# Reordering the start of the expert stage: layer-norm copies split from row squares, bias parts split from the temperature, and early projection and distance matmuls moved

A Trainium2 kernel in raw Bass, reviewed for correctness before it was run.

## The reference

~~~python
import numpy as np
import jax
import jax.numpy as jnp
def _softmax(x, axis=-1):
    return jax.nn.softmax(x, axis=axis)
def _gelu(x):
    return jax.nn.gelu(x, approximate=True)
def _silu(x):
    return jax.nn.silu(x)
def _sigmoid(x):
    return jax.nn.sigmoid(x)
def _layernorm(x, axis=-1, eps=1e-05):
    m = jnp.mean(x, axis=axis, keepdims=True)
    v = jnp.var(x, axis=axis, keepdims=True)
    return (x - m) / jnp.sqrt(v + eps)
def _scatter_add(tgt, idx, src, axis=0):
    return tgt.at[idx].add(src)
def _segment_sum(src, seg, n):
    return jax.ops.segment_sum(src, seg, n)
kernel_name = 'mk_xattn_ffn_d1_seqx_r2_00abdd'
def setup_inputs(seed: int=0):
    np.random.seed(seed)
    _w = jnp.asarray
    def _rec_inputs():
        import jax
        import jax.numpy as jnp
        _rk = jax.random.key(seed)
        x = -0.0002928 + 1 * jax.random.normal(jax.random.fold_in(_rk, 1), (8, 224, 512), jnp.float32)
        _lenS = 224 - jax.random.randint(jax.random.fold_in(_rk, 7), (8,), 0, max(1, 224 // 4) + 1, jnp.int32)
        _lenS2 = 750 - jax.random.randint(jax.random.fold_in(_rk, 8), (8,), 0, max(1, 750 // 4) + 1, jnp.int32)
        _ctx_1024P = jax.random.normal(jax.random.fold_in(_rk, 11), (8, 16, 512), jnp.float32)
        _ctx_1024c = jax.random.dirichlet(jax.random.fold_in(_rk, 511), 0.3 * jnp.ones((16,), jnp.float32), (8, 750))
        _ctx_1024t = jnp.einsum('bsk,bkd->bsd', _ctx_1024c, _ctx_1024P)
        _ctx_1024t = _ctx_1024t * jax.lax.rsqrt(jnp.mean(jnp.square(_ctx_1024t)) + 1e-12) * 0.953939
        ctx_1024 = -1.39393e-06 + 0.999914 * (_ctx_1024t + 0.3 * jax.random.normal(jax.random.fold_in(_rk, 611), (8, 750, 512), jnp.float32))
        fside_1xSxS2_0 = 0.000675642 + 1.00031 * jax.random.normal(jax.random.fold_in(_rk, 12), (1, 224, 750), jnp.float32)
        _validS = jnp.arange(224)[None, :] < _lenS[:, None]
        _validS2 = jnp.arange(750)[None, :] < _lenS2[:, None]
        _causal = jnp.tril(jnp.ones((224, 224), dtype=bool))
        mask_BxS2_bk0 = jnp.logical_not(jnp.broadcast_to(_validS2[:, :], (8, 750)))
        return (x, ctx_1024, fside_1xSxS2_0, mask_BxS2_bk0)
    x, ctx_1024, fside_1xSxS2_0, mask_BxS2_bk0 = _rec_inputs()
    def _L0_xattn_setup():
        import jax, jax.numpy as jnp
        import numpy as np
        EMBED_DIM = 512
        NUM_HEADS = 16
        HEAD_DIM = EMBED_DIM // NUM_HEADS
        SCALING = float(HEAD_DIM * 1.0) ** (-0.5)
        NEG_INF = float(np.finfo(np.float32).min)
        key = jax.random.key(seed)
        ks = jax.random.split(key, 8)
        B, T, S, E = (2, 1024, 1024, EMBED_DIM)
        return {'query': jax.random.normal(ks[0], (B, T, E), jnp.float32), 'key': jax.random.normal(ks[1], (B, S, E), jnp.float32), 'value': jax.random.normal(ks[2], (B, S, E), jnp.float32), 'attn_bias': jax.random.normal(ks[3], (1, T, S), jnp.float32), 'key_padding_mask': jax.random.randint(ks[4], (B, S), 0, 2).astype(bool), 'in_proj_w': jax.random.normal(ks[5], (3 * E, E), jnp.float32) * E ** (-0.5), 'in_proj_b': jnp.zeros((3 * E,), jnp.float32), 'out_proj_w': jax.random.normal(ks[6], (E, E), jnp.float32) * E ** (-0.5), 'out_proj_b': jnp.zeros((E,), jnp.float32)}
    _L0_xattn_all = _L0_xattn_setup()
    _L0_xattn_in = {k: v for k, v in _L0_xattn_all.items() if k in ('in_proj_w', 'in_proj_b', 'out_proj_w', 'out_proj_b')}
    del _L0_xattn_all
    def _L0_ffn_setup():
        import jax, jax.numpy as jnp
        import numpy as np
        IN_DIM, OUT_DIM, N_PROTO, RANK = (512, 512, 32, 16)
        key = jax.random.key(seed)
        ks = jax.random.split(key, 5)
        x = jax.random.normal(ks[0], (2, 2048, IN_DIM), dtype=jnp.float32)
        prototypes = jax.random.normal(ks[1], (N_PROTO, IN_DIM), dtype=jnp.float32) * 0.02
        B = jax.random.normal(ks[2], (N_PROTO, RANK, IN_DIM), dtype=jnp.float32) * 0.02
        A = jax.random.normal(ks[3], (N_PROTO, OUT_DIM, RANK), dtype=jnp.float32) * 0.02
        bias = jnp.zeros((N_PROTO, OUT_DIM), dtype=jnp.float32)
        temp = jnp.asarray(1.0, dtype=jnp.float32)
        return {'x': x, 'prototypes': prototypes, 'B': B, 'A': A, 'bias': bias, 'temp': temp}
    _L0_ffn_all = _L0_ffn_setup()
    _L0_ffn_in = {k: v for k, v in _L0_ffn_all.items() if k in ('prototypes', 'B', 'A', 'bias', 'temp')}
    del _L0_ffn_all
    return {'x': x, 'ctx_1024': ctx_1024, 'fside_1xSxS2_0': fside_1xSxS2_0, 'mask_BxS2_bk0': mask_BxS2_bk0, 'L0_xattn_in_proj_w': _L0_xattn_in['in_proj_w'], 'L0_xattn_in_proj_b': _L0_xattn_in['in_proj_b'], 'L0_xattn_out_proj_w': _L0_xattn_in['out_proj_w'], 'L0_xattn_out_proj_b': _L0_xattn_in['out_proj_b'], 'L0_ffn_prototypes': _L0_ffn_in['prototypes'], 'L0_ffn_B': _L0_ffn_in['B'], 'L0_ffn_A': _L0_ffn_in['A'], 'L0_ffn_bias': _L0_ffn_in['bias'], 'L0_ffn_temp': _L0_ffn_in['temp']}
def reference(x, ctx_1024, fside_1xSxS2_0, mask_BxS2_bk0, L0_xattn_in_proj_w, L0_xattn_in_proj_b, L0_xattn_out_proj_w, L0_xattn_out_proj_b, L0_ffn_prototypes, L0_ffn_B, L0_ffn_A, L0_ffn_bias, L0_ffn_temp):
    import jax
    import jax.numpy as jnp
    def _L0_xattn_ref(query, key, value, attn_bias, key_padding_mask, in_proj_w, in_proj_b, out_proj_w, out_proj_b):
        import jax, jax.numpy as jnp
        import numpy as np
        EMBED_DIM = 512
        NUM_HEADS = 16
        HEAD_DIM = EMBED_DIM // NUM_HEADS
        SCALING = float(HEAD_DIM * 1.0) ** (-0.5)
        NEG_INF = float(np.finfo(np.float32).min)
        B, T, E = query.shape
        S = key.shape[1]
        H, D = (NUM_HEADS, HEAD_DIM)
        w_q, w_k, w_v = (in_proj_w[:E], in_proj_w[E:2 * E], in_proj_w[2 * E:])
        b_q, b_k, b_v = (in_proj_b[:E], in_proj_b[E:2 * E], in_proj_b[2 * E:])
        q = (query @ w_q.T + b_q).reshape(B, T, H, D)
        k = (key @ w_k.T + b_k).reshape(B, S, H, D)
        v = (value @ w_v.T + b_v).reshape(B, S, H, D)
        scores = jnp.einsum('bthd,bshd->bhts', q * SCALING, k)
        scores = scores + attn_bias[None]
        scores = jnp.where(key_padding_mask[:, None, None, :], NEG_INF, scores)
        attn = jax.nn.softmax(scores, axis=-1)
        out = jnp.einsum('bhts,bshd->bthd', attn, v).reshape(B, T, E)
        return out @ out_proj_w.T + out_proj_b
    def _L0_ffn_ref(x, prototypes, B, A, bias, temp):
        import jax, jax.numpy as jnp
        import numpy as np
        IN_DIM, OUT_DIM, N_PROTO, RANK = (512, 512, 32, 16)
        lead = x.shape[:-1]
        xf = x.reshape(-1, IN_DIM)
        x2 = jnp.sum(xf * xf, axis=1, keepdims=True)
        p2 = jnp.sum(prototypes * prototypes, axis=1)
        d2 = x2 + p2[None, :] - 2.0 * (xf @ prototypes.T)
        dists = jnp.sqrt(jnp.maximum(d2, 0.0))
        t = jnp.maximum(jnp.abs(temp), 0.1)
        w = jax.nn.softmax(-dists / t, axis=1)
        topw, topi = jax.lax.top_k(w, 2)
        topw = topw / jnp.sum(topw, axis=1, keepdims=True)
        out = jnp.zeros((xf.shape[0], OUT_DIM), dtype=xf.dtype)
        for tslot in range(2):
            idx = topi[:, tslot]
            wt = topw[:, tslot:tslot + 1]
            h = jnp.einsum('nri,ni->nr', B[idx], xf)
            y = jnp.einsum('nor,nr->no', A[idx], h) + bias[idx]
            out = out + wt * y
        return out.reshape(*lead, OUT_DIM)
    x = x + _L0_xattn_ref(_layernorm(x, axis=-1), ctx_1024, ctx_1024, fside_1xSxS2_0, mask_BxS2_bk0, L0_xattn_in_proj_w, L0_xattn_in_proj_b, L0_xattn_out_proj_w, L0_xattn_out_proj_b)
    x = x + _L0_ffn_ref(_layernorm(x, axis=-1), L0_ffn_prototypes, L0_ffn_B, L0_ffn_A, L0_ffn_bias, L0_ffn_temp)
    return x
_drawn_inputs = setup_inputs
def setup_inputs(seed=0):
    import zlib
    import numpy as np
    out = dict(_drawn_inputs(seed))
    spreads = {'L0_xattn_in_proj_b': (0.0, 0.1),
     'L0_xattn_out_proj_b': (0.0, 0.1),
     'L0_ffn_bias': (0.0, 0.1)}
    factors = {}
    for name, (base, spread) in spreads.items():
        noise = np.random.default_rng([zlib.crc32(name.encode()), seed]).standard_normal(out[name].shape)
        drawn = base * np.exp(spread * noise) if base else spread * noise
        out[name] = jnp.asarray(drawn.astype(out[name].dtype))
    for name, factor in factors.items():
        out[name] = (out[name] * factor).astype(out[name].dtype)
    return out
~~~

## The kernel before

This version passed the check below.

Parts that the change does not touch are left out, as marked.

~~~python
import itertools
import numpy as np
from contextlib import ExitStack
import concourse.bass as bass
from concourse import mybir
F32 = mybir.dt.float32
F32R = mybir.dt.float32r
U8 = mybir.dt.uint8
ALU = mybir.AluOpType
ACT = mybir.ActivationFunctionType
AX = mybir.AxisListType
P = 128
B, T, E = 8, 224, 512
S = 750
H, D = 16, 32
NP, RK = 32, 16
KT = E // P
HG = P // D
NG = H // HG
TC = 2
TW = T // TC
ST = 6
SW = S // ST
SH = (376, 374)
SO = (0, 376)
UG = HG * TC
UB = H * TC
SCALE = float(D) ** -0.5
EPS = 1e-5
FMAX = float(np.finfo(np.float32).max)
# ... lines 31 to 56 left out
HC = 376
HALF_AT = (0, S - HC)
K_AT = (0, 2)
PB = H
PAIRS = B * PB
BANKS = ST // 2
SLOTS = 6
CHUNKS_AT = (10, 11, 13, 14, PB, PB + 1, PB + 2, PB + 4, PB + 5, PB + 6, PB + 8, PB + 9)
EARLY = 3
OUT_PAIRS = ((4, 6, 7), (8, 10, 11), (12, 14, 15))
OUT_CUTS = (0, 1, 2, 5, 7, 8, 8)
SPLITS_AT = {2: 0, 5: 1, 9: 2, 13: 3}
BIASES_AT = {3: 0, 7: 1, 11: 2, 14: 3}
ATTENDED_AT = {1: 0, 4: 1, 8: 2, 12: 3}
BT = ST // 2
PIECES = (0.1, 0.28, 0.45, 0.6, 0.72)
SUM_SHARE = 0.25
MASKED = 2.0 ** 127
BIAS_MAX = 2.0 ** 126
KEYS, VALUES, QUERIES = "keys", "values", "queries"
KEY_TILES = [(KEYS, i) for i in range(2 * NG)]
VALUE_TILES = [(VALUES, s) for s in range(ST)]
QUERY_TILES = [(QUERIES, j) for j in range(NG // 2)]
FIRST_TILES = KEY_TILES + QUERY_TILES + VALUE_TILES
NEXT_TILES = [tile for half in range(2) for pair in itertools.zip_longest(
# ... lines 82 to 84 left out
NT = len(FIRST_TILES)
HALF_A_TILES = (2 * NG + NG // 2 + 3, 2 * NG)
STEPS = {KEYS: 3 * KT, VALUES: 3 * KT, QUERIES: 6 * KT}
WEIGHT = {KEYS: 171, VALUES: 231, QUERIES: 110}
X_AT = (3, 4)
# ... lines 90 to 112 left out
CUTS = [None] + [step_shares(b) for b in range(1, B)]
# ... lines 114 to 131 left out
class Shared:
    def __init__(self, nc, ctx):
        def sb(name, shape, dt=F32):
            return ctx.enter_context(nc.sbuf_tensor(name, shape, dt))
# ... lines 136 to 143 left out
        self.v_first = sb("v_first", [P, ST, E])
        self.x1_first = cut(self.v_first, 0, [TW, EARLY * TC, E])
        self.at_hi = sb("at_hi", [P, KT, T], F32R)
        self.at_lo = sb("at_lo", [P, KT, T], F32R)
        self.xb = sb("xb", [TW, TC, E])
        self.at_loaded = ctx.enter_context(nc.semaphore("at_loaded"))
        self.xr_loaded = ctx.enter_context(nc.semaphore("xr_loaded"))
        self.bo_loaded = ctx.enter_context(nc.semaphore("bo_loaded"))
        self.at_hi_ready = ctx.enter_context(nc.semaphore("at_hi_ready"))
        self.at_ready = ctx.enter_context(nc.semaphore("at_ready"))
        self.xb_ready = ctx.enter_context(nc.semaphore("xb_ready"))
        self.o_ready = ctx.enter_context(nc.semaphore("o_ready"))
        self.x1_ready = ctx.enter_context(nc.semaphore("x1_ready"))
        self.y2_ready = ctx.enter_context(nc.semaphore("y2_ready"))
        self.attn_stored = [ctx.enter_context(nc.semaphore(f"attn_stored{p}")) for p in range(2)]
# ... lines 159 to 161 left out
def split_attended(eng, sh, part, at_loaded, loads, b, passed):
# ... lines 163 to 166 left out
    eng.wait_ge(sh.at_hi_ready, b + 1)
    eng.tensor_tensor(lo[:, :, :], sh.at_in, hi[:, :, :].bitcast(F32), ALU.subtract).then_inc(sh.at_ready, 1)
def add_output_bias(eng, sh, bo_row, xr_loaded, loads):
    eng.wait_ge(xr_loaded, 16 * loads)
# ... lines 171 to 173 left out
def weave(nc, x, ctx_t, bias, bias_t, mask, w_in_t, b_in, bv, b_out, scratch, attn_t, w_dram, sh):
    with ExitStack() as ctx:
        def sb(name, shape, dt=F32):
            return ctx.enter_context(nc.sbuf_tensor(name, shape, dt))
        def sem(name):
            return ctx.enter_context(nc.semaphore(name))
        def ps(name, shape):
            return ctx.enter_context(nc.psum_tensor(name, shape, F32))
# ... lines 182 to 184 left out
        NBLK = 3
        MROW = NBLK * D
# ... lines 187 to 310 left out
        def _(eng):
# ... lines 312 to 335 left out
            def load_keys(n, half):
                b, g = divmod(n, NG)
                p = n % 2
                heads = slice(2 * half, 2 * half + 2)
                rows = slice(g * P + 2 * half * D, g * P + (2 * half + 2) * D)
                landed = kq_loaded[p][half]
                if n >= 2:
# ... lines 343 to 354 left out
                for j in range(NBLK):
                    eng.dma_start(k_st[p][j * D:(j + 1) * D, heads, :].bitcast(F32),
                                  scratch["k"][b, (0, 1, 0)[j], rows, :]
                                  .rearrange("(r d) s -> d r s", d=D)).then_inc(landed, 16)
                    eng.dma_start(q_st[p][j * D:(j + 1) * D, heads, :].bitcast(F32),
                                  scratch["q"][b, (0, 0, 1)[j], rows, :]
                                  .rearrange("(r d) t -> d r t", d=D)).then_inc(landed, 16)
            def store_attn(n):
# ... lines 363 to 437 left out
        def _(eng):
# ... lines 439 to 454 left out
            def split(b, f, k):
# ... lines 456 to 460 left out
                eng.wait_ge(ctx_hi_done[f], KT * b + k + 1)
                eng.tensor_tensor(ctx_lo[f][:, k, :], src, ctx_hi[f][:, k, :].bitcast(F32), ALU.subtract)\
                   .then_inc(ctx_ready[f], 1)
            def split_tile(b, n):
                kind, i = tiles_of(b)[n]
                parts = part_count(b, n)
                if kind == KEYS:
# ... lines 468 to 474 left out
                    eng.tensor_tensor(k_lo[r][:, 0:SH[f]], k_full[r][:, 0:SH[f]], k_hi[r][:, 0:SH[f]].bitcast(F32),
                                      ALU.subtract).then_inc(k_ready, 1)
                if kind == QUERIES:
                    r, before = query_staging(b, i)
# ... lines 479 to 483 left out
                    eng.tensor_tensor(q_lo[r][:, :, :], q_full[:, :, :], q_hi[r][:, :, :].bitcast(F32),
                                      ALU.subtract).then_inc(q_ready, 1)
            def load_weights(i):
                j, k = divmod(i, KT)
# ... lines 488 to 490 left out
            def split_weights(i):
# ... lines 492 to 495 left out
                eng.wait_ge(wf_hi_done, i + 1)
                eng.tensor_tensor(w_lo[j][:, k, :], wf_stage[i % 2], w_hi[j][:, k, :].bitcast(F32), ALU.subtract)\
                   .then_inc(wf_lo_done, 1)
            def root(b):
# ... lines 500 to 707 left out
        def _(eng):
            def low_tile(b, n):
                kind, i = tiles_of(b)[n]
                src = acc[n % 2]
                if kind == KEYS:
# ... lines 713 to 715 left out
                    nc.vector.scalar_tensor_tensor(
                        k_lo[r][:, 0:SH[f]], src[:, 0:SH[f]], bias_col[:, NG + g:NG + g + 1],
                        k_hi[r][:, 0:SH[f]].bitcast(F32), ALU.add, ALU.subtract).then_inc(k_ready, 1)
                elif kind == QUERIES:
                    r, before = query_staging(b, i)
                    eng.wait_ge(q_hi_ready, NG * b + 2 * i + 2)
                    for m in range(2):
                        g = 2 * i + m
                        last = nc.vector.scalar_tensor_tensor(
                            q_lo[r][:, m, :], src[:, m * T:(m + 1) * T], nbq[:, g:g + 1],
                            q_hi[r][:, m, :].bitcast(F32), ALU.add, ALU.subtract)
                    last.then_inc(q_ready, 1)
            def low_x(b, c, src):
                eng.wait_ge(xt_hi_ready, TC * b + c + 1)
                nc.vector.tensor_tensor(xt_lo[:, :, c * TW:(c + 1) * TW],
                                        src[:, 0:KT * TW].rearrange("p (k t) -> p k t", k=KT),
                                        xt_hi[:, :, c * TW:(c + 1) * TW].bitcast(F32), ALU.subtract)\
                    .then_inc(xt_ready, 1)
            def x_stats(b, c):
# ... lines 735 to 752 left out
            def normalise_rows():
                eng.wait_ge(newton_step, 4 * B + 4)
                eng.wait_ge(wf_lo_done, len(w_dram) * KT)
                for c in range(TC):
                    last = nc.vector.tensor_scalar(sh.y2[:, c, :], sh.x1_first[:, c, :], mv[:, c, 0:1],
                                                   nwt[:, 3, c:c + 1], ALU.subtract, ALU.mult)
                last.then_inc(sh.y2_ready, 1)
            def newton(b):
# ... lines 761 to 769 left out
            def normalise(b, c):
                eng.wait_ge(newton_step, 4 * b + 4)
                nc.vector.tensor_scalar(x_in[:, c, :], x_in[:, c, :], mv[:, c, 0:1], nwt[:, 3, c:c + 1],
                                        ALU.subtract, ALU.mult).then_inc(xn_ready, 1)
            def low_queries(k):
                eng.wait_ge(wq_hi_ready, k + 1)
                nc.vector.scalar_tensor_tensor(w_lo[0][:, k, :], w_stage[0][:, k, :], -SCALE,
                                               w_hi[0][:, k, :].bitcast(F32), ALU.mult, ALU.subtract)\
                    .then_inc(wq_ready, 1)
            def low_values(k):
                eng.wait_ge(wv_hi_ready, k + 1)
                nc.vector.tensor_tensor(w_lo[2][:, k, :], w_stage[2][:, k, :], w_hi[2][:, k, :].bitcast(F32),
                                        ALU.subtract).then_inc(wv_ready, 1)
            def negate_bias(c):
                eng.wait_ge(bias_loaded, 16)
# ... lines 785 to 806 left out
            def keep_signs():
                eng.wait_ge(masked_ps_ready, 1)
                nc.vector.tensor_scalar(neg_keep[:, :], out_ps[0:SW, 0:B], 1.0, None, ALU.subtract)\
                    .then_inc(keep_ready, 1)
            def negate_mean(b):
# ... lines 812 to 823 left out
            for k in range(KT):
                eng.wait_ge(wk_hi_ready, k + 1)
                nc.vector.tensor_tensor(w_lo[1][:, k, :], w_stage[1][:, k, :], w_hi[1][:, k, :].bitcast(F32),
                                        ALU.subtract).then_inc(wk_ready, 1)
                eng.wait_ge(ctx_hi_done[0], k + 1)
                nc.vector.tensor_tensor(ctx_lo[0][:, k, :], ctx_raw[:, k, :], ctx_hi[0][:, k, :].bitcast(F32),
                                        ALU.subtract).then_inc(ctx_ready[0], 1)
            eng.wait_ge(bias_col_loaded, 16)
            nc.vector.tensor_scalar(nbq[:, :], bias_col[:, 0:NG], -SCALE, None, ALU.mult).then_inc(nbq_ready, 1)
            eng.wait_ge(nbq_ready, 1)
            for n in range(NT):
# ... lines 835 to 845 left out
                if n < 2:
                    for k in range(2 * n, 2 * n + 2):
                        eng.wait_ge(ctx_hi_done[1], k + 1)
                        nc.vector.tensor_tensor(ctx_lo[1][:, k, :], ctx_raw_b[:, k, :],
                                                ctx_hi[1][:, k, :].bitcast(F32), ALU.subtract)\
                            .then_inc(ctx_ready[1], 1)
                if n == 2:
# ... lines 853 to 921 left out
        def _(eng):
# ... lines 923 to 925 left out
            PASSES = ((0, 0), (0, 1), (1, 0))
            def project_steps(b, m0, m1):
                first = 0
                for n, (kind, i) in enumerate(tiles_of(b)):
# ... lines 930 to 963 left out
                    first = end
            def project_out(n, m0, m1):
                for m in range(m0, m1):
                    c, r = divmod(m, 3 * NG)
# ... lines 968 to 1061 left out
            for q in range(PAIRS + 2):
# ... lines 1063 to 1066 left out
                def beside(i):
                    project_steps(b + 1, m[i], m[i + 1])
                    for batch, step in out:
                        project_out(batch, step + OUT_CUTS[i], step + OUT_CUTS[i + 1])
                beside(0)
                if q < PAIRS:
# ... lines 1073 to 1099 left out
def finish(nc, x, attn_t, b_out, protos, protos_t, f_bias, temp, out, sh):
    with ExitStack() as ctx:
        def sb(name, shape, dt=F32):
            return ctx.enter_context(nc.sbuf_tensor(name, shape, dt))
        def sem(name):
            return ctx.enter_context(nc.semaphore(name))
        def ps(name, shape):
            return ctx.enter_context(nc.psum_tensor(name, shape, F32))
        PM = P // RK
        MT = NP // PM
# ... lines 1110 to 1115 left out
        p2 = sb("p2", [NP, 1])
        bst_raw = sb("bst_raw", [P, E])
        bst_hi = sb("bst_hi", [P, E], F32R)
        bst = sb("bst", [P, E], F32R)
        temp_col = sb("temp_col", [TW, 1])
        t_neg = sb("t_neg", [TW, 1])
# ... lines 1122 to 1125 left out
        at_ready, xb_ready = sh.at_ready, sh.xb_ready
        x1 = sb("x1", [TW, B - EARLY, TC, E])
        bo_row = sb("bo_row", [TW, E])
        y2 = sh.y2
# ... lines 1130 to 1140 left out
        dist = sb("dist", [TW, TC, NP])
        near = sb("near", [TW, TC, NP])
        top = sb("top", [TW, TC, 8])
        top_at = sb("top_at", [TW, TC, 8], mybir.dt.uint32)
        top_f = sb("top_f", [TW, TC, 2])
        gap = sb("gap", [TW, TC])
        ez = sb("ez", [TW, TC])
        ez1 = sb("ez1", [TW, TC])
        wt = sb("wt", [TW, 2, TC])
        pick = sb("pick", [TW, 2, TC, NP])
        route = sb("route", [TW, TC, NP])
        route_st = sb("route_st", [TW, TC, 4, NP], F32R)
        route_wide = sb("route_wide", [TW, TC, NP, RK])
        route_t = sb("route_t", [P, T], F32R)
        h_sb = sb("h_sb", [P, MT, T])
        gated = sb("gated", [P, MT, T])
        g_hi = sb("g_hi", [P, MT, T], F32R)
        g_lo = sb("g_lo", [P, MT, T], F32R)
        y_out = [sb(f"y_out{c}", [TW, E]) for c in range(TC)]
        big = [ps(f"big{c}", [P, 512]) for c in range(TC)]
        tr = [ps(f"tr{c}", [P, 512]) for c in range(TC)]
        dot_ps = ps("dot_ps", [P, 512])
        route_ps = ps("route_ps", [P, 512])
        h_ps = [ps(f"h_ps{j}", [P, 512]) for j in range(2)]
        pt_loaded = sem("pt_loaded")
        protos_loaded = sem("protos_loaded")
        small_loaded = sem("small_loaded")
        bst_ready = sem("bst_ready")
        small_step = sem("small_step")
        small_ready = sem("small_ready")
        pt_ready = sem("pt_ready")
        p2_ready = sem("p2_ready")
        passed = sem("passed3")
        at_more_loaded = sem("at_more_loaded")
        xr_more_loaded = sem("xr_more_loaded")
        bo_row_loaded = sem("bo_row_loaded")
        iota_ready = sem("iota_ready")
        o_ready, x1_ready, y2_ready = sh.o_ready, sh.x1_ready, sh.y2_ready
        ln_step = sem("ln_step3")
        veps_ready = sem("veps_ready3")
        sd_ready = sem("sd_ready3")
        x2_ready = sem("x2_ready")
        yt_ps_ready = sem("yt_ps_ready")
        yt_hi_ready = sem("yt_hi_ready")
        yt_ready = sem("yt_ready")
        dot_ps_ready = sem("dot_ps_ready")
        dot_ready = sem("dot_ready")
        dot_t_ready = sem("dot_t_ready")
        d2_ready = sem("d2_ready")
        dist_ready = sem("dist_ready")
        top_step = sem("top_step")
        gap_ready = sem("gap_ready")
        ez_ready = sem("ez_ready")
        route_ready = sem("route_ready")
        route_st_ready = sem("route_st_ready")
        wide_ready = sem("wide_ready")
        route_ps_ready = sem("route_ps_ready")
# ... lines 1198 to 1210 left out
        TOPS = 10
        LAST = B - 1
        block = ctx.enter_context(nc.Block())
        @block.sync
        def _(eng):
# ... lines 1216 to 1223 left out
            for r in range(4):
                eng.dma_start(bst_raw[r * NP:(r + 1) * NP, :], f_bias).then_inc(small_loaded, 16)
            eng.dma_start(temp_col[:, :], temp.partition_broadcast(TW)).then_inc(small_loaded, 16)
            for b in range(B):
                store(b)
            for c in range(TC):
                eng.wait_ge(y_stored[c], 1 + 16 * B)
        @block.gpsimd
        def _(eng):
            eng.iota(iota[:, :], [[1, NP]], 0, 0, allow_small_or_imprecise_dtypes=True).then_inc(iota_ready, 1)
            def load(b):
                eng.wait_ge(at_ready, b)
                eng.wait_ge(xb_ready, b)
                load_attended(eng, sh, x, attn_t, b, at_more_loaded, xr_more_loaded)
            def split(b):
                eng.wait_ge(o_ready, TC * b)
                eng.wait_ge(y2_ready, b - EARLY)
                split_attended(eng, sh, (at_hi, at_lo), at_more_loaded, b - EARLY, b, passed)
                eng.wait_ge(x1_ready, TC * b)
                add_output_bias(eng, sh, bo_row[:, :], xr_more_loaded, b - EARLY)
            eng.dma_start(bo_row[:, :], b_out.partition_broadcast(TW)).then_inc(bo_row_loaded, 16)
            for p in range(2):
                eng.wait_ge(sh.attn_stored[p], 1 + 16 * B * NG // 2)
            eng.wait_ge(bo_row_loaded, 16)
            for b in range(EARLY + 1, B):
                load(b)
                split(b)
        @block.scalar
        def _(eng):
            for started in (wide_ready, g_hi_ready, x2_ready):
                eng.sem_inc(started, 1)
            def deviation(b):
                eng.wait_ge(veps_ready, b)
                nc.scalar.activation(sd[:, :], veps[:, :], ACT.Sqrt).then_inc(sd_ready, 1)
            def norm(b):
                eng.wait_ge(y2_ready, b + 1)
                for c in range(TC):
                    eng.wait_ge(yt_ps_ready, TC * b + c + 1)
                    nc.scalar.activation(yt_hi[:, :, c * TW:(c + 1) * TW],
                                         tr[c][:, 0:KT * TW].rearrange("p (k t) -> p k t", k=KT),
                                         ACT.Copy).then_inc(yt_hi_ready, 1)
                for c in range(TC):
                    eng.wait_ge(x2_ready, 1 + TC * b + c)
                    nc.scalar.activation(squares[:, :], y2[:, c, :], ACT.Square,
                                         accum_out=x2[:, c:c + 1]).then_inc(x2_ready, 1)
            def copy_h(b, j):
                eng.wait_ge(h_ps_ready, 2 * b + j + 1)
                nc.scalar.activation(h_sb[:, 2 * j:2 * j + 2, :],
                                     h_ps[j][:, 0:2 * T].rearrange("p (m t) -> p m t", m=2),
                                     ACT.Copy).then_inc(h_ready, 1)
            def distance_root(b):
                eng.wait_ge(d2_ready, b + 1)
                nc.scalar.activation(dist[:, :, :], d2[:, :, :], ACT.Sqrt).then_inc(dist_ready, 1)
            def second_weight(b):
                eng.wait_ge(gap_ready, b + 1)
                nc.scalar.activation(ez[:, :], gap[:, :], ACT.Exp, scale=inv_t[:, 0:1]).then_inc(ez_ready, 1)
            def widen_route(b):
                eng.wait_ge(route_ready, b + 1)
                nc.scalar.activation(route_wide[:, :, :, :],
                                     route[:, :, :].unsqueeze(3).broadcast_to([TW, TC, NP, RK]),
                                     ACT.Copy).then_inc(wide_ready, 1)
            def route_turned(b):
                eng.wait_ge(route_ps_ready, 1 + b + 1)
                nc.scalar.activation(route_t[:, :], route_ps[:, 0:T], ACT.Copy).then_inc(route_t_ready, 1)
            def experts(b):
                eng.wait_ge(gated_ready, b + 1)
                nc.scalar.activation(g_hi[:, :, :], gated[:, :, :], ACT.Copy).then_inc(g_hi_ready, 1)
            norm(0)
            eng.wait_ge(pt_loaded, 16)
            nc.scalar.activation(pt_hi[:, :, :], pt_stage[:, :, :], ACT.Copy).then_inc(small_step, 1)
            eng.wait_ge(protos_loaded, 16)
            nc.scalar.activation(proto_squares[:, :], protos_sb[:, :], ACT.Square, accum_out=p2[:, :])\
                .then_inc(p2_ready, 1)
            eng.wait_ge(p2_ready, 1)
            deviation(1)
            eng.wait_ge(small_loaded, 16 * 5)
            nc.scalar.activation(bst_hi[:, :], bst_raw[:, :], ACT.Copy).then_inc(bst_ready, 1)
            distance_root(0)
            eng.wait_ge(small_ready, 1)
            second_weight(0)
            copy_h(0, 0)
            copy_h(0, 1)
            widen_route(0)
            norm(1)
            for b in range(LAST):
                projecting = b + EARLY + 2 < B
                route_turned(b)
                experts(b)
                if b + 2 < B:
                    deviation(b + 2)
                if not projecting:
                    copy_h(b + 1, 0)
                distance_root(b + 1)
                second_weight(b + 1)
                if projecting:
                    copy_h(b + 1, 0)
                copy_h(b + 1, 1)
                widen_route(b + 1)
                if b + 2 < B:
                    norm(b + 2)
            eng.wait_ge(y_ps_ready, TC * (LAST - 1) + 1)
            for c in range(TC):
                eng.wait_ge(tail_gated, c + 1)
                if c == 1:
                    eng.wait_ge(y_ps_ready, TC * LAST)
                nc.scalar.activation(g_hi[:, :, c * TW:(c + 1) * TW], gated[:, :, c * TW:(c + 1) * TW], ACT.Copy)\
                    .then_inc(tail_g_hi, 1)
            route_turned(LAST)
        @block.vector
        def _(eng):
            for started in (y_ready,):
                eng.sem_inc(started, 1)
            def small_first():
                eng.wait_ge(small_step, 1)
                nc.vector.tensor_tensor(pt_lo[:, :, :], pt_stage[:, :, :], pt_hi[:, :, :].bitcast(F32), ALU.subtract)\
                    .then_inc(pt_ready, 1)
            def small_later():
                eng.wait_ge(bst_ready, 1)
                for r in range(4):
                    rows = slice(r * NP, (r + 1) * NP)
                    if r % 2 == 0:
                        nc.vector.tensor_copy(bst[rows, :], bst_hi[rows, :].bitcast(F32))
                    else:
                        nc.vector.tensor_tensor(bst[rows, :], bst_raw[rows, :], bst_hi[rows, :].bitcast(F32),
                                                ALU.subtract)
                nc.vector.tensor_scalar(t_neg[:, :], temp_col[:, :], -1.0, 0.1, ALU.mult, ALU.max)\
                    .then_inc(small_step, 1)
                eng.wait_ge(small_step, 2)
                nc.vector.tensor_tensor(t_abs[:, :], temp_col[:, :], t_neg[:, :], ALU.max).then_inc(small_step, 1)
                eng.wait_ge(small_step, 3)
                nc.vector.reciprocal(inv_t[:, :], t_abs[:, :]).then_inc(small_ready, 1)
                eng.wait_ge(iota_ready, 1)
            def residual(b, c):
                if c == 0:
                    eng.wait_ge(xb_ready, b + 1)
                eng.wait_ge(o_ready, TC * b + c + 1)
                nc.vector.tensor_tensor(x1_of(b)[:, c, :], big[c][0:TW, :], xb[:, c, :], ALU.add)\
                    .then_inc(x1_ready, 1)
            def x1_of(b):
                return sh.x1_first[:, TC * b:TC * (b + 1), :] if b < EARLY else x1[:, b - EARLY, :, :]
            def norm(b):
                eng.wait_ge(x1_ready, TC * (b + 1))
                layer_norm_stats(nc, eng, x1_of(b), stats, mv, veps, ln_step, 9 * (b - 1), passed)\
                    .then_inc(veps_ready, 1)
            def normalise(b):
                eng.wait_ge(sd_ready, b)
                rsqrt_refined(nc, eng, sd, veps, rstd, nwt, ln_step, 9 * (b - 1) + 4)
                eng.wait_ge(x2_ready, 1 + TC * b)
                for c in range(TC):
                    last = nc.vector.tensor_scalar(y2[:, c, :], x1_of(b)[:, c, :], mv[:, c, 0:1],
                                                   nwt[:, 3, c:c + 1], ALU.subtract, ALU.mult)
                last.then_inc(y2_ready, 1)
            def yt_low(b):
                for c in range(TC):
                    eng.wait_ge(yt_hi_ready, TC * b + c + 1)
                    nc.vector.tensor_tensor(yt_lo[:, :, c * TW:(c + 1) * TW],
                                            tr[c][:, 0:KT * TW].rearrange("p (k t) -> p k t", k=KT),
                                            yt_hi[:, :, c * TW:(c + 1) * TW].bitcast(F32), ALU.subtract)\
                        .then_inc(yt_ready, 1)
            def routing_dot(b):
# ... lines 1384 to 1386 left out
            def routing(b):
# ... lines 1388 to 1400 left out
                eng.wait_ge(top_step, n + 3)
                nc.vector.tensor_tensor(gap[:, :], top[:, :, 1], top[:, :, 0], ALU.subtract).then_inc(gap_ready, 1)
                for c in range(TC):
                    nc.vector.max_index(top_at[:, c, :], top[:, c, :], near[:, c, :]).then_inc(top_step, 1)
                eng.wait_ge(top_step, n + 5)
                nc.vector.tensor_copy(top_f[:, :, :], top_at[:, :, 0:2]).then_inc(top_step, 1)
            def routing_weights(b):
                n = TOPS * b
                eng.wait_ge(ez_ready, b + 1)
# ... lines 1410 to 1430 left out
                nc.vector.tensor_tensor(route_st[:, :, 2:4, :], route[:, :, :].unsqueeze(2).broadcast_to(two),
                                        route_st[:, :, 0:2, :].bitcast(F32), ALU.subtract)\
                    .then_inc(route_st_ready, 1)
            def gate(b):
# ... lines 1435 to 1442 left out
            def gated_low(b):
                eng.wait_ge(g_hi_ready, 1 + b + 1)
                nc.vector.tensor_tensor(g_lo[:, :, :], gated[:, :, :], g_hi[:, :, :].bitcast(F32), ALU.subtract)\
                    .then_inc(g_ready, 1)
            def result(b, c):
                eng.wait_ge(y_ps_ready, TC * b + c + 1)
                eng.wait_ge(y_stored[c], 1 + 16 * b)
                nc.vector.tensor_tensor(y_out[c][:, :], h_ps[c][0:TW, :], x1_of(b)[:, c, :], ALU.add)\
                    .then_inc(y_ready, 1)
            def tail_gate(c):
                eng.wait_ge(h_ready, 2 * LAST + 2)
                eng.wait_ge(wide_ps_ready, TC * LAST + c + 1)
                nc.vector.tensor_tensor(gated[:, :, c * TW:(c + 1) * TW],
                                        big[c][:, 0:MT * TW].rearrange("p (m t) -> p m t", m=MT),
                                        h_sb[:, :, c * TW:(c + 1) * TW], ALU.mult).then_inc(tail_gated, 1)
            def tail_low(c):
                eng.wait_ge(tail_g_hi, c + 1)
                nc.vector.tensor_tensor(g_lo[:, :, c * TW:(c + 1) * TW], gated[:, :, c * TW:(c + 1) * TW],
                                        g_hi[:, :, c * TW:(c + 1) * TW].bitcast(F32), ALU.subtract)\
                    .then_inc(tail_g, 1)
            yt_low(0)
            small_first()
            norm(1)
            residual(EARLY, 0)
            residual(EARLY, 1)
            eng.wait_ge(p2_ready, 1)
            routing_dot(0)
            normalise(1)
            small_later()
            routing(0)
            residual(EARLY + 1, 0)
            residual(EARLY + 1, 1)
            routing_weights(0)
            yt_low(1)
            for b in range(LAST):
                ahead = b + EARLY + 2
                if b:
                    result(b - 1, 1)
                gate(b)
                routing_dot(b + 1)
                if b + 2 < B:
                    norm(b + 2)
                gated_low(b)
                if ahead < B:
                    residual(ahead, 0)
                routing(b + 1)
                if ahead < B:
                    residual(ahead, 1)
                if b + 2 < B:
                    normalise(b + 2)
                routing_weights(b + 1)
                result(b, 0)
                if b + 2 < B:
                    yt_low(b + 2)
            tail_gate(0)
            tail_gate(1)
            tail_low(0)
            result(LAST - 1, 1)
            tail_low(1)
            for c in range(TC):
                result(LAST, c)
        @block.tensor
        def _(eng):
# ... lines 1506 to 1515 left out
            def w_of(j):
                return lambda a, k: (w_hi, w_lo)[a][j][:, k, :]
            def project_out(b, c):
                if c == 0:
                    eng.wait_ge(at_ready, b + 1)
                if b > EARLY:
                    eng.wait_ge(x1_ready, TC * (b - 1) + c + 1)
                if b > EARLY + 1:
                    eng.wait_ge(gated_ready, b - EARLY - 1)
                three_passes(big[c][0:TW, :], lambda a, k: (at_hi, at_lo)[a][:, k, c * TW:(c + 1) * TW], w_of(0), NG)\
                    .then_inc(o_ready, 1)
            def transpose_y(b):
                eng.wait_ge(y2_ready, b + 1)
                for c in range(TC):
# ... lines 1530 to 1532 left out
                    last.then_inc(yt_ps_ready, 1)
            def distances(b):
                eng.wait_ge(yt_ready, TC * (b + 1))
                three_passes(dot_ps[0:NP, 0:T], lambda a, k: (pt_hi, pt_lo)[a][:, k, :],
# ... lines 1537 to 1556 left out
            def transpose_routes(b):
                eng.wait_ge(wide_ready, 1 + b + 1)
                for c in range(TC):
                    if b < LAST:
                        eng.wait_ge(x1_ready, TC * min(b + EARLY + 1, LAST) + c + 1)
                    else:
                        eng.wait_ge(gated_ready, LAST)
# ... lines 1564 to 1569 left out
                eng.wait_ge(route_st_ready, 2 * b + 2)
                for c in range(TC):
                    last = nc.tensor.transpose(route_ps[:, c * TW:(c + 1) * TW],
                                               route_st[:, c, :, :].rearrange("t r n -> t (r n)").bitcast(F32),
                                               ident[0:TW, 0:TW])
                last.then_inc(route_ps_ready, 1)
            def up(b, c, m0=0, m1=MT):
                if m0 == 0:
                    if b < LAST:
                        eng.wait_ge(h_ready, 2 * (b + 1) + c + 1)
                        eng.wait_ge(g_ready, b + 1)
                    else:
                        eng.wait_ge(y_ready, 1 + TC * (LAST - 1) + c + 1)
                        eng.wait_ge(tail_g, c + 1)
                three_passes(h_ps[c][0:TW, :],
                             lambda a, k: (g_hi, g_lo)[a][:, m0 + k, c * TW:(c + 1) * TW],
                             lambda a, k: (w_hi, w_lo)[a][2][:, m0 + k, :], m1 - m0, first=(m0 == 0), last=False)
                if m1 == MT:
                    eng.wait_ge(route_t_ready, b + 1)
                    nc.tensor.matmul(h_ps[c][0:TW, :], route_t[:, c * TW:(c + 1) * TW], bst[:, :],
                                     start=False, stop=True).then_inc(y_ps_ready, 1)
            transpose_y(0)
            for c in range(TC):
                project_out(EARLY, c)
            eng.wait_ge(pt_ready, 1)
            distances(0)
            down(0, 0, 0)
            transpose_dot(0)
            for c in range(TC):
                project_out(EARLY + 1, c)
            down(0, 0, 1)
            down(0, 1, 0)
            down(0, 1, 1)
            transpose_y(1)
            eng.wait_ge(small_ready, 1)
            for b in range(LAST):
                ahead = b + EARLY + 2
                transpose_routes(b)
                distances(b + 1)
                if ahead < B:
                    project_out(ahead, 0)
                    transpose_dot(b + 1)
                    project_out(ahead, 1)
                    down(b + 1, 0, 0)
                else:
                    down(b + 1, 0, 0)
                    transpose_dot(b + 1)
                down(b + 1, 0, 1)
                down(b + 1, 1, 0)
                down(b + 1, 1, 1)
                up(b, 0)
                if b + 2 < B:
                    transpose_y(b + 2)
                    up(b, 1)
                else:
                    up(b, 1, 0, 2)
                    transpose_routes(LAST)
                    up(b, 1, 2, MT)
            for c in range(TC):
                up(LAST, c)
def build(nc, x, ctx_t, bias, bias_t, mask, w_in_t, b_in, bv, w_out_t, b_out, protos, protos_t, fb_t, fa_t, f_bias, temp,
          out):
    scratch = {
        "q": nc.dram_tensor("q_parts", [B, 2, E, T], F32, kind="Internal").ap(),
        "k": nc.dram_tensor("k_parts", [B, 2, E, S], F32, kind="Internal").ap(),
        "v": nc.dram_tensor("v_all", [B, NG, SW, ST, P], F32, kind="Internal").ap(),
        "zeros": nc.dram_tensor("zero_row", [1, HG, T], F32, kind="Internal").ap(),
        "mask": nc.dram_tensor("mask_rows", [B, S], F32, kind="Internal").ap(),
    }
    attn_t = nc.dram_tensor("attn_t", [B, E, T], F32, kind="Internal").ap()
# ... lines 1640 to 1643 left out
def kernel(**inputs):
# ... lines 1645 to 1668 left out
    for name, a in laid.items():
        a = np.ascontiguousarray(a)
        arrays[f"in_{name}"] = a
        args.append(nc.dram_tensor(f"in_{name}", a.shape, mybir.dt.from_np(a.dtype), kind="ExternalInput").ap())
    out = nc.dram_tensor("out", (B, T, E), F32, kind="ExternalOutput").ap()
# ... lines 1674 to 1677 left out
~~~

## The change

The change shortens the path into the steady loop of `finish`. The scalar engine's `norm` becomes `yt_high` and `row_squares`, so batch 1's transposed rows can be rounded before the remaining prologue work. The vector engine does the temperature first and defers the split of the expert bias, which now signals through its own semaphore `bst_parts_ready`. The tensor engine finishes batch 0's down projections and `transpose_y(1)` before `project_out(EARLY + 1)`, and issues `distances(1)` ahead of the loop.

~~~diff
--- before.py
+++ after.py
@@ -1165,8 +1165,9 @@
         pt_loaded = sem("pt_loaded")
         protos_loaded = sem("protos_loaded")
         small_loaded = sem("small_loaded")
         bst_ready = sem("bst_ready")
+        bst_parts_ready = sem("bst_parts_ready")
         small_step = sem("small_step")
         small_ready = sem("small_ready")
         pt_ready = sem("pt_ready")
         p2_ready = sem("p2_ready")
@@ -1254,15 +1255,16 @@
                 eng.sem_inc(started, 1)
             def deviation(b):
                 eng.wait_ge(veps_ready, b)
                 nc.scalar.activation(sd[:, :], veps[:, :], ACT.Sqrt).then_inc(sd_ready, 1)
-            def norm(b):
+            def yt_high(b):
                 eng.wait_ge(y2_ready, b + 1)
                 for c in range(TC):
                     eng.wait_ge(yt_ps_ready, TC * b + c + 1)
                     nc.scalar.activation(yt_hi[:, :, c * TW:(c + 1) * TW],
                                          tr[c][:, 0:KT * TW].rearrange("p (k t) -> p k t", k=KT),
                                          ACT.Copy).then_inc(yt_hi_ready, 1)
+            def row_squares(b):
                 for c in range(TC):
                     eng.wait_ge(x2_ready, 1 + TC * b + c)
                     nc.scalar.activation(squares[:, :], y2[:, c, :], ACT.Square,
                                          accum_out=x2[:, c:c + 1]).then_inc(x2_ready, 1)
@@ -1287,9 +1289,10 @@
                 nc.scalar.activation(route_t[:, :], route_ps[:, 0:T], ACT.Copy).then_inc(route_t_ready, 1)
             def experts(b):
                 eng.wait_ge(gated_ready, b + 1)
                 nc.scalar.activation(g_hi[:, :, :], gated[:, :, :], ACT.Copy).then_inc(g_hi_ready, 1)
-            norm(0)
+            yt_high(0)
+            row_squares(0)
             eng.wait_ge(pt_loaded, 16)
             nc.scalar.activation(pt_hi[:, :, :], pt_stage[:, :, :], ACT.Copy).then_inc(small_step, 1)
             eng.wait_ge(protos_loaded, 16)
             nc.scalar.activation(proto_squares[:, :], protos_sb[:, :], ACT.Square, accum_out=p2[:, :])\
@@ -1298,14 +1301,15 @@
             deviation(1)
             eng.wait_ge(small_loaded, 16 * 5)
             nc.scalar.activation(bst_hi[:, :], bst_raw[:, :], ACT.Copy).then_inc(bst_ready, 1)
             distance_root(0)
+            copy_h(0, 0)
             eng.wait_ge(small_ready, 1)
             second_weight(0)
-            copy_h(0, 0)
+            yt_high(1)
             copy_h(0, 1)
             widen_route(0)
-            norm(1)
+            row_squares(1)
             for b in range(LAST):
                 projecting = b + EARLY + 2 < B
                 route_turned(b)
                 experts(b)
@@ -1319,9 +1323,10 @@
                     copy_h(b + 1, 0)
                 copy_h(b + 1, 1)
                 widen_route(b + 1)
                 if b + 2 < B:
-                    norm(b + 2)
+                    yt_high(b + 2)
+                    row_squares(b + 2)
             eng.wait_ge(y_ps_ready, TC * (LAST - 1) + 1)
             for c in range(TC):
                 eng.wait_ge(tail_gated, c + 1)
                 if c == 1:
@@ -1336,17 +1341,20 @@
             def small_first():
                 eng.wait_ge(small_step, 1)
                 nc.vector.tensor_tensor(pt_lo[:, :, :], pt_stage[:, :, :], pt_hi[:, :, :].bitcast(F32), ALU.subtract)\
                     .then_inc(pt_ready, 1)
-            def small_later():
+            def bias_parts():
                 eng.wait_ge(bst_ready, 1)
                 for r in range(4):
                     rows = slice(r * NP, (r + 1) * NP)
                     if r % 2 == 0:
-                        nc.vector.tensor_copy(bst[rows, :], bst_hi[rows, :].bitcast(F32))
+                        last = nc.vector.tensor_copy(bst[rows, :], bst_hi[rows, :].bitcast(F32))
                     else:
-                        nc.vector.tensor_tensor(bst[rows, :], bst_raw[rows, :], bst_hi[rows, :].bitcast(F32),
-                                                ALU.subtract)
+                        last = nc.vector.tensor_tensor(bst[rows, :], bst_raw[rows, :], bst_hi[rows, :].bitcast(F32),
+                                                       ALU.subtract)
+                last.then_inc(bst_parts_ready, 1)
+            def temperature():
+                eng.wait_ge(small_loaded, 16 * 5)
                 nc.vector.tensor_scalar(t_neg[:, :], temp_col[:, :], -1.0, 0.1, ALU.mult, ALU.max)\
                     .then_inc(small_step, 1)
                 eng.wait_ge(small_step, 2)
                 nc.vector.tensor_tensor(t_abs[:, :], temp_col[:, :], t_neg[:, :], ALU.max).then_inc(small_step, 1)
@@ -1467,14 +1475,15 @@
             residual(EARLY, 1)
             eng.wait_ge(p2_ready, 1)
             routing_dot(0)
             normalise(1)
-            small_later()
+            temperature()
             routing(0)
+            routing_weights(0)
+            yt_low(1)
             residual(EARLY + 1, 0)
             residual(EARLY + 1, 1)
-            routing_weights(0)
-            yt_low(1)
+            bias_parts()
             for b in range(LAST):
                 ahead = b + EARLY + 2
                 if b:
                     result(b - 1, 1)
@@ -1594,19 +1603,21 @@
             eng.wait_ge(pt_ready, 1)
             distances(0)
             down(0, 0, 0)
             transpose_dot(0)
-            for c in range(TC):
-                project_out(EARLY + 1, c)
             down(0, 0, 1)
             down(0, 1, 0)
             down(0, 1, 1)
             transpose_y(1)
-            eng.wait_ge(small_ready, 1)
+            for c in range(TC):
+                project_out(EARLY + 1, c)
+            distances(1)
+            eng.wait_ge(bst_parts_ready, 1)
             for b in range(LAST):
                 ahead = b + EARLY + 2
                 transpose_routes(b)
-                distances(b + 1)
+                if b:
+                    distances(b + 1)
                 if ahead < B:
                     project_out(ahead, 0)
                     transpose_dot(b + 1)
                     project_out(ahead, 1)
~~~

## The check

The check is the build for the chip, then a run in the instruction-level simulator with its race detector on. The run must end, and the outputs must be finite and agree with the reference within bounds. The ways it can end:

A. it passes
B. a data race: two accesses to the same memory (SBUF, PSUM or DRAM) that nothing orders, a PSUM bank conflict among them
C. a semaphore race: a wait that different increments can meet, or an increment or clear that is not ordered with a wait and can change what the wait sees
D. deadlock or hang: instructions wait on each other for ever, whether the build finds the cycle, the simulator stops, or the run times out
E. NaN or inf turns up in an output or on the way
F. wrong values: finite, but they differ from the reference by more than the check allows
G. a read of memory that was never written or still holds another tile's data, or an access out of bounds
H. the build refuses the kernel: no space, an operand or instruction that the hardware rules do not allow, or a check of the builder such as low-precision accumulation
I. the chip stops the program with an error

## The review, before the run

**`dot_ps` under the early `distances(1)` (least trusted).** It used to follow `transpose_routes(0)`, whose `wide_ready` wait placed it after `routing(0)` on the vector engine. It now runs first.
- Its own wait is `eng.wait_ge(yt_ready, TC * (b + 1))`, which is 4. Only `yt_low` raises `yt_ready`, by two per batch, so 4 means `yt_low(1)` is done.
- The vector order is `routing_dot(0)`, `routing(0)`, `routing_weights(0)`, `yt_low(1)`. Every batch 0 read of `dot_ps` has ended, even if the transposed dot shares that bank.
- The loop skips the call at b=0 (`if b:`), so `distances` still runs once per batch, eight times.

**What an earlier `dot_ps_ready` = 2 no longer implies.** It no longer shows that `transpose_routes(0)` is finished.
- `routing_dot(1)` overwrites `dot`. Its reader `transpose_dot(0)` is finished, because `routing(0)` consumed its result.
- `routing(1)` and `routing_weights(1)` need `transpose_dot(1)`, which still follows `transpose_routes(0)` on the tensor engine. Route buffers therefore stay ordered.

**`yt_hi` and `yt_lo` overwritten while batch 0 is in use.** `yt_high(1)` now precedes `copy_h(0, 1)`, which used to prove that the down matmuls were done.
- It still waits `yt_ps_ready` at 3 and 4, raised by `transpose_y(1)`, which the tensor engine issues after `down(0, 1, 1)`. The Trainium skill's TensorE page says matmuls complete in program order, so `distances(0)` and every `down(0, ...)` have read `yt_hi`.
- The vector reader `yt_low(0)` precedes `normalise(1)`, and `y2_ready` = 2 covers it.
- `yt_low(1)` waits `yt_hi_ready`, so `yt_lo` inherits the same order.

**`tr` banks.** `transpose_y(1)` waits `y2_ready` = 2, after `yt_low(0)`. Scalar and vector reads of one bank are ordered by `yt_hi_ready`.

**`x2` and `y2`.**
- `x2_ready` starts at 1, reaches 3 after `row_squares(0)` and 5 after `row_squares(1)`.
- `row_squares(1)` follows `widen_route(0)`, which waits for `route_ready`, so `routing(0)` has read the old `x2`.
- `normalise(2)` waits for 5. By then the scalar engine has also passed `yt_high(1)`, so the transposes have finished with `y2`.
- For `routing(1)`, `gated_low(0)` already waits for `experts(0)`, which follows `row_squares(1)`.

**`bst`.** The tensor engine's first use is in `up(0, 0)`, after `bst_parts_ready` = 1. The increment sits on the r=3 instruction, last of four on an in-order engine. Each pair of inputs starts in the same quadrant.

**Temperature.** `temp_col` is now guarded by `small_loaded` at 80, four bias loads plus one. `small_step` goes 1, 2, 3 as before. The `iota_ready` wait remains in `temperature`.

**`big` banks and x1 counts.** `project_out(4, c)` waits `x1_ready` at 7+c from `residual(3, c)`. `residual(4, c)` raises it to 9+c, which `transpose_routes(0)` awaits. `split(5)` still waits `o_ready` = 10 and `x1_ready` = 10 before it replaces the attended tiles and `xb`.

**Adjacent vector work.** `routing(0)` and `routing_weights(0)` now touch. At b=6 the old loop already ran `routing(7)` and `routing_weights(7)` back to back, so the internal waits suffice.

**Deadlock.**
- Vector: `routing(0)` needs `transpose_dot(0)` and `distance_root(0)`. `routing_weights(0)` needs `second_weight(0)`, which precedes `yt_high(1)`.
- Scalar: `copy_h(0, 0)` needs only the first two downs. `yt_high(1)` needs `transpose_y(1)`, which needs `normalise(1)`, ahead of all these vector waits.
- Tensor: `project_out(4)` needs `split(4)`, which needs `project_out(3)` and `residual(3)`. `distances(1)` needs `yt_low(1)`, which no longer waits behind `residual(4)`. `bias_parts` needs `residual(4)`, whose `project_out(4)` is already issued.
- No edge closes a cycle.

**Resources and numerics.** One semaphore is added, no buffer. Arithmetic, shapes and dtypes are unchanged. The remaining doubt is the omitted bodies of `routing`, `gate` and `transpose_dot`.

A 92%, B 4%, C 1%, D 1%, E 0.3%, F 0.7%, G 0.5%, H 0.4%, I 0.1%.
Forecast: A.

## The result

The version passed the check. It also gave the right result on a Trainium2 chip.

## An earlier try

An earlier version of this change failed with a data race:

~~~text
RaceCondition: Single-core race (core 0)
READ(yt_hi) without proper synchronization with prior op WRITE(yt_hi) which is Activation instruction #876, but this READ is only synchronized with Activation instructions through #873.
Prior Instruction I-11988 : ACT Activation wait:S[yt_ps_ready]>=3 out=[dt.float32r@yt_hi_set:[[896, 128], [224, 4], [1, 112]]] in=[dt.float32@tr0_set:[[512, 128], [1, 448]], 0, 1, 0] func=ActivationFunctionType.Copy  update:S[yt_hi_ready]++1
Current Instruction I-12932 :  PE Matmult out=[dt.float32@h_ps0_set+224:[[512, 128], [1, 224]]] in=[dt.float32r@yt_hi_set:[[896, 128], [1, 224]], dt.float32r@w_hi1_set+128:[[2048, 128], [1, 128]]] start_tensor_calc=True stop_tensor_calc=False tile_size=(128, 128) tile_position=(0, 0) 
~~~

From that version to this one:

~~~diff
--- before.py
+++ after.py
@@ -1296,25 +1296,25 @@
             nc.scalar.activation(pt_hi[:, :, :], pt_stage[:, :, :], ACT.Copy).then_inc(small_step, 1)
             eng.wait_ge(protos_loaded, 16)
             nc.scalar.activation(proto_squares[:, :], protos_sb[:, :], ACT.Square, accum_out=p2[:, :])\
                 .then_inc(p2_ready, 1)
             eng.wait_ge(p2_ready, 1)
             deviation(1)
             eng.wait_ge(small_loaded, 16 * 5)
             nc.scalar.activation(bst_hi[:, :], bst_raw[:, :], ACT.Copy).then_inc(bst_ready, 1)
             distance_root(0)
-            yt_high(1)
+            copy_h(0, 0)
             eng.wait_ge(small_ready, 1)
             second_weight(0)
+            yt_high(1)
+            copy_h(0, 1)
+            widen_route(0)
             row_squares(1)
-            copy_h(0, 0)
-            widen_route(0)
-            copy_h(0, 1)
             for b in range(LAST):
                 projecting = b + EARLY + 2 < B
                 route_turned(b)
                 experts(b)
                 if b + 2 < B:
                     deviation(b + 2)
                 if not projecting:
                     copy_h(b + 1, 0)
                 distance_root(b + 1)
@@ -1472,21 +1472,21 @@
             small_first()
             norm(1)
             residual(EARLY, 0)
             residual(EARLY, 1)
             eng.wait_ge(p2_ready, 1)
             routing_dot(0)
             normalise(1)
             temperature()
             routing(0)
+            routing_weights(0)
             yt_low(1)
             residual(EARLY + 1, 0)
-            routing_weights(0)
             residual(EARLY + 1, 1)
             bias_parts()
             for b in range(LAST):
                 ahead = b + EARLY + 2
                 if b:
                     result(b - 1, 1)
                 gate(b)
                 routing_dot(b + 1)
                 if b + 2 < B:
@@ -1598,24 +1598,24 @@
                     nc.tensor.matmul(h_ps[c][0:TW, :], route_t[:, c * TW:(c + 1) * TW], bst[:, :],
                                      start=False, stop=True).then_inc(y_ps_ready, 1)
             transpose_y(0)
             for c in range(TC):
                 project_out(EARLY, c)
             eng.wait_ge(pt_ready, 1)
             distances(0)
             down(0, 0, 0)
             transpose_dot(0)
+            down(0, 0, 1)
+            down(0, 1, 0)
+            down(0, 1, 1)
             transpose_y(1)
             for c in range(TC):
                 project_out(EARLY + 1, c)
-            down(0, 0, 1)
-            down(0, 1, 0)
-            down(0, 1, 1)
             distances(1)
             eng.wait_ge(bst_parts_ready, 1)
             for b in range(LAST):
                 ahead = b + EARLY + 2
                 transpose_routes(b)
                 if b:
                     distances(b + 1)
                 if ahead < B:
                     project_out(ahead, 0)
~~~

## Which parts matter

Each of these was run through the same check:

- the change without its part at lines 1604 to 1608 (from `eng.wait_ge(small_ready, 1)`) of the kernel before: deadlocked ("DeadlockException: Deadlock detected! / simulate(): machine quiescent with 56 timeline(s) still parked — deadlock: /   core 0 I-11861: parked on SemWait { wait: SyncWait { sync_type: semaphore, id: 248, ant_name: Some("y_ready"), wait_mode: sem_ge_imm, wait_value: Some(2), wait_reg: None }, receive_overhead_ns: 0 }")

## Why

**`yt_hi` and the place of the batch 0 down matmuls.** This place decided the result.
- `yt_high(1)` overwrites `yt_hi` once `eng.wait_ge(yt_ps_ready, TC * b + c + 1)` sees 3 and 4. Those counts come from `transpose_y(1)`.
- The tensor order is now `distances(0)`, `down(0, 0, 0)`, `transpose_dot(0)`, `down(0, 0, 1)`, `down(0, 1, 0)`, `down(0, 1, 1)`, `transpose_y(1)`. Every batch 0 reader of `yt_hi` on the tensor engine stands ahead of the transposes that release the overwrite. The vector reader `yt_low(0)` stands ahead of `normalise(1)`, for which those transposes wait.
- The Trainium skill's TensorE page says matmuls complete in program order, so count 3 proves those reads finished.

The earlier try put `transpose_y(1)` and `project_out(EARLY + 1, c)` between `down(0, 0, 0)` and `down(0, 0, 1)`. The Activation in the message has `wait:S[yt_ps_ready]>=3`, which is b=1, c=0 of `yt_high`. The matmul writes `h_ps0_set+224`, one T-wide block on, which fits `down(0, 0, 1)`, the first down after the transposes there. That Activation could replace batch 0's rows while batch 0 still needed them.

A wait added to the matmul would have been no cure. It would have ordered the read after the write and handed batch 1's rows to batch 0 (not run). The write had to come after batch 0's reads, by a wait in front of `yt_high(1)` or by code order; this version changed the order.

That repair also moved scalar and vector lines. No run isolates them. The scalar move bears on the printed pair too: `copy_h(0, 0)` now precedes `yt_high(1)`, and its wait on `h_ps_ready` stands for both halves of `h_ps[0]`, so it covers `down(0, 0, 1)`. It does not cover `down(0, 1, 0)` and `down(0, 1, 1)`; the tensor move puts those ahead as well.

**`project_out(EARLY + 1, c)`.** The run without lines 1604 to 1608 deadlocked, but it does not test the early `distances(1)`. That part also holds the only remaining call of `project_out(EARLY + 1, c)`, since the old call was removed by another part of the change. Without it:
- Vector parks in front of `residual(EARLY + 1, 0)`, at `eng.wait_ge(o_ready, TC * b + c + 1)` with value 9. Batches 0 to 3 give 8.
- Tensor parks in `transpose_routes(0)`, which wants `x1_ready` at 9, the increment of that same residual. Its next projection, `project_out(5, 0)`, comes later in code. That also needs `at_ready` 6 from `split(5)`, which waits for `o_ready` 10.

The printed waiter, on `y_ready` at 2, is a victim. `y_ready` starts at 1, and only `result` raises it afterwards, later in vector order than the parked residual.

**Early `distances(1)`.** It waits for `yt_ready` 4, raised by `yt_low(1)`. On vector, `yt_low(1)` now stands ahead of `residual(EARLY + 1, 0)`. On tensor, `project_out(EARLY + 1, c)` stands ahead of `distances(1)`. Turning both orders round would make a cycle: tensor waits for `yt_low(1)` behind a residual, which waits for a projection behind `distances(1)` (not run). `yt_low(1)` also follows `routing_dot(0)` and `routing(0)`, so the printed order puts batch 0's use of `dot_ps` first. `if b:` keeps one call per batch.

**`temp_col`.** Formerly `eng.wait_ge(bst_ready, 1)` covered the temperature through the scalar engine's wait for 80. That wait moved into `bias_parts`. In the printed code, the signal latest in scalar order that vector has waited for before `temperature()` is `sd_ready` 1 from `deviation(1)`, which precedes the scalar wait. The new `eng.wait_ge(small_loaded, 16 * 5)` is therefore the ordering. Without it, `t_neg` would read `temp_col` with no order after its load (not run).

**`bst`.** `bst_parts_ready` is raised by the last of four vector writes. `up(0, 0)` also waits for `g_ready` 1 from `gated_low(0)`, later on vector than `bias_parts()`, so the new wait may be redundant. No run settles that.

The bodies of `down`, `routing`, `gate` and `transpose_dot` are left out. For their inner waits, the evidence is the pass itself.

## On a chip

The chip run agreed with the reference, so the simulator's verdict is supported there, though one right result does not show that every timing is safe. The Trainium skill's DMA page warns that DMAs sharing a semaphore can meet a partial count early. By the printed code `small_loaded` counts five loads and both waiters ask for the full 80, so that hazard does not arise on it.

## The review in hindsight

The forecast was right. The deciding step is the one on `yt_hi`: `transpose_y(1)`, "which the tensor engine issues after `down(0, 1, 1)`", with the conclusion that every `down(0, ...)` has read `yt_hi`. It also noticed that `copy_h(0, 1)` no longer gives that proof. The earlier try had neither this tensor order nor `copy_h(0, 1)` ahead of `yt_high(1)`, and it raced.

The deadlock bullet on `project_out(4)` and `residual(4)` traced the link that the run with a part removed cuts.

The ranking could have been better, though the steps themselves were right. `dot_ps` was named as least trusted, while `yt_hi` came third. The latter has a single buffer for all batches, and one moved line on the tensor engine lets it be overwritten early. `temp_col` was closed correctly, but without saying that the new wait is now its only ordering in the printed code.

## What to carry to other kernels

When a producer for the next batch is moved earlier, list every reader, on every engine, of the single buffer whose overwrite it permits, and check that each is known to have finished before the overwrite, whether by completion order ahead of the instruction whose semaphore permits it or by a wait. A race report of a read without order after a write can mean that the read stands too late in code: ask which batch's data it needs before adding a wait. When a run without one part of a change deadlocks, check whether that part also carried the only call of something that moved.
